# A change to a kernel

A Trainium2 kernel in raw Bass. Each change is traced through the code before it is run; then its result is given, and at the end why.

## The inputs

From the reference program:

~~~python
kernel_name = 'mk_xattn_seq_d1_seqx_r4_006ec0'
~~~

The reference program's inputs, by name, type and shape:

~~~text
x: float32 [16, 256, 256]
ctx_1024: float32 [16, 77, 256]
L0_xattn_W_qkv: float32 [768, 256]
L0_xattn_b_qkv: float32 [768]
L0_xattn_W_o: float32 [256, 256]
L0_xattn_b_o: float32 [256]
L0_xattn_ln_gamma: float32 [256]
L0_xattn_ln_beta: float32 [256]
~~~

## The kernel

This version passes the check below. Parts that the changes do not touch are left out, as marked.

~~~python
import math
from contextlib import ExitStack
import concourse.bass as bass
from concourse import mybir
F32 = mybir.dt.float32
F32R = mybir.dt.float32r
BF16 = mybir.dt.bfloat16
FP16 = mybir.dt.float16
I32 = mybir.dt.int32
U32 = mybir.dt.uint32
ALU = mybir.AluOpType
ACT = mybir.ActivationFunctionType
AX = mybir.AxisListType
B, SQ, D, SKV, H = 16, 256, 256, 77, 16
DK = D // H
P = 128
HALVES = 2
HH = H // HALVES
KC = D // P
QT = SQ // P
PAIR = 2 * SQ
PACKED = HH * SKV
TILES = -(-PACKED // P)
WIDE = TILES * P
UNITS = HALVES * TILES // 2
DMAX_HEADS = HH // 2
DMAX = QT * HALVES * 2
VW = DK + 1
VP = 3
GROUP = 4
GROUPS = B // GROUP
GK = GROUP * SKV
KSLOTS = 4
PSLOTS = 4
P32SLOTS = 2
MROWS = 32
LOW_TILES = 3
LN_EPS = 1e-5
SCALE = 1.0 / math.sqrt(DK)
EXP_SHIFT = 10 * math.log(2.0)
NEWTON = 3
LOOP_STEPS = 4
LOOPS = 2
LOOP_FIRST = 4
LAST_STEP = B + 2
CHAIN = 3 + 3 * NEWTON
def segments():
    out = []
    for t in range(TILES):
        for h in range(HH):
            a, b = max(P * t, SKV * h), min(P * (t + 1), SKV * (h + 1))
            if a < b:
                out.append((t, h, a - P * t, a - SKV * h, b - a, len(out)))
    return out
SEGMENTS = segments()
NSEG = len(SEGMENTS)
class Step:
    def __init__(self, first, i=None):
        self.first, self.i = first, i
        s = first
        self.scores = 0 <= s < B
        self.maxima = -1 <= s < B - 1
        self.output = 0 <= s - 1 < B
        self.norm = 0 <= s - 2 < B
        self.store = 0 <= s - 3 < B
        self.project_q = s % 2 == 0 and 0 <= s <= B - 4
        self.split_x = s % 2 == 1 and -1 <= s <= B - 5
        self.load_k = s % 2 == 0 and 2 <= s <= B - 4
    def lin(self, a, c, by=1):
        v = (a * self.first + c) // by
        return v if self.i is None else self.i * (a * LOOP_STEPS // by) + v
    def wait(self, eng, sem, a, c, by=1):
        if (a * self.first + c) // by > (0 if self.i is None else -1):
            eng.wait_ge(sem, self.lin(a, c, by))
    def batch(self, tensor, back, axis):
        if self.i is None:
            return tensor[self.first - back] if axis == 0 else tensor[:, self.first - back]
        at = bass.ds(self.lin(1, -back), 1)
        return (tensor[at].squeeze(0) if axis == 0 else tensor[:, at].squeeze(1))
def all_steps(eng, emit):
    for s in range(LOOP_FIRST):
        emit(Step(s))
    with eng.Fori(0, LOOPS) as i:
        for k in range(LOOP_STEPS):
            emit(Step(LOOP_FIRST + k, i))
    for s in range(LOOP_FIRST + LOOPS * LOOP_STEPS, LAST_STEP + 1):
        emit(Step(s))
def cross_attention_kernel(nc, xT, x, cT, wqT, wkT, wvT, woT, bias_cols, bias_rows, ident,
                           minus_low, minus_high, out):
    ctx = ExitStack()
    with ctx:
        def sb(name, shape, dt, stack=ctx):
            return stack.enter_context(nc.sbuf_tensor(name, shape, dt))
        def sem(name):
            return ctx.enter_context(nc.semaphore(name))
# ... lines 96 to 100 left out
        vblk_all = sb("vblk", [P, B * HALVES * NSEG * VP * VW], BF16)
        vblk = vblk_all[:].rearrange("p (b f n v w) -> p b f n v w", f=HALVES, n=NSEG, v=VP, w=VW)
        xT_raw = sb("xT_raw", [P, KC, PAIR], F32)
        xT_h, xT_l = sb("xT_h", [P, KC, PAIR], F32R), sb("xT_l", [P, KC, PAIR], F32R)
        q_low = [sb(f"q_low{n}", [P, HALVES, PAIR], F32R) for n in range(2)]
        q_high = [sb(f"q_high{n}", [P, HALVES, PAIR], F32R) for n in range(2)]
        q_lo = [sb(f"q_lo{n}", [P, HALVES, PAIR], F32R) for n in range(2)]
        ident_sb = sb("ident_sb", [P, P], F32)
        cols_sb = sb("cols_sb", [P, 3 * HALVES], F32)
        bq_sb, bk_sb, bv_sb = (cols_sb[:, HALVES * n:HALVES * (n + 1)] for n in range(3))
        rows_sb = sb("rows_sb", [P, 3 * D], F32)
        bo_sb, gamma_sb, beta_sb = (rows_sb[:, D * n:D * (n + 1)] for n in range(3))
        maxima = sb("maxima", [P, QT, MROWS], F32)
        shift = sb("shift", [P, 1], F32)
        recip = sb("recip", [P, QT, H], F32)
        stats = sb("stats", [P, QT, 6], F32)
        meanvar = sb("meanvar", [P, QT, 2], F32)
        rs_v, rs_y, rs_t = sb("rs_v", [P, QT], F32), sb("rs_y", [P, 2, QT], F32), sb("rs_t", [P, QT], F32)
        early = ExitStack()
        w_raw = sb("w_raw", [P, 4, KC, D], F32, early)
        wk_h, wk_l = sb("wk_h", [P, KC, D], F32R, early), sb("wk_l", [P, KC, D], F32R, early)
        wv_h, wv_l = sb("wv_h", [P, KC, D], F32R, early), sb("wv_l", [P, KC, D], F32R, early)
        c_raw = sb("c_raw", [P, 2, KC, GK], F32, early)
        c_h, c_l = sb("c_h", [P, 2, KC, GK], F32R, early), sb("c_l", [P, 2, KC, GK], F32R, early)
        vrest = sb("vrest", [SKV, 2, 2, D], F32, early)
        early.close()
        p32 = sb("p32", [P, P32SLOTS, 2, SQ], F32)
        p_h, p_l = sb("p_h", [P, PSLOTS, 2, SQ], FP16), sb("p_l", [P, PSLOTS, 2, SQ], FP16)
        ctx_n = sb("ctx_n", [P, QT, D], F32)
        ctx_h, ctx_l = sb("ctx_h", [P, HALVES, SQ], F32R), sb("ctx_l", [P, HALVES, SQ], F32R)
# ... lines 131 to 133 left out
        def bank(name, shape):
            return ctx.enter_context(nc.psum_tensor(name, shape, F32))
        ps_s = [bank(f"ps_s{n}", [P, 2, SQ]) for n in range(2)]
        ps_acc = [bank(f"ps_acc{n}", [P, 512]) for n in range(2)]
        ps_d = [bank(f"ps_d{n}", [P, 512]) for n in range(2)]
# ... lines 139 to 142 left out
        ld_xT = sem("ld_xT")
# ... lines 144 to 148 left out
        minus_set, shift_set = sem("minus_set"), sem("shift_set")
# ... lines 150 to 155 left out
        x_hi, x_lo = sem("x_hi"), sem("x_lo")
        pe_q, q_hi, q_lo_done = sem("pe_q"), sem("q_hi"), sem("q_lo_done")
        pe_d, max_done, pe_m, m_done = sem("pe_d"), sem("max_done"), sem("pe_m"), sem("m_done")
        pe_s, exp32, exp16, rest16 = sem("pe_s"), sem("exp32"), sem("exp16"), sem("rest16")
        pe_e, rec_done, norm_done = sem("pe_e"), sem("rec_done"), sem("norm_done")
# ... lines 161 to 165 left out
        xT_v = xT.rearrange("(k p) q -> p k q", p=P)
# ... lines 167 to 169 left out
        WK, WV, WQ, WO = range(4)
        split_w = {WK: (wk_h, wk_l), WQ: (wq_h, wq_l), WV: (wv_h, wv_l), WO: (wo_h, wo_l)}
        V_TASKS = B // 2
        low_rows, high_rows = slice(P - MROWS, P), slice(0, MROWS)
# ... lines 174 to 179 left out
        def _(sp):
            def load_weight(n, w):
                sp.dma_start(w_raw[:, n], w.rearrange("(k p) n -> p k n", p=P)).then_inc(ld_w[n], 16)
            def load_k(batch, slot):
                for h in range(HH):
                    rows = slice(DK * h, DK * (h + 1))
                    sp.dma_start(
                        kblk[rows, 2 * slot:2 * slot + 2, :, :, SKV * h:SKV * (h + 1)].rearrange("p b f l k -> p (b f l) k").bitcast(F32),
                        kT[rows, bass.ds(batch, 2)].rearrange("p b f l k -> p (b f l) k").bitcast(F32)).then_inc(ld_k[slot], 16)
            def load_v(part):
                sp.wait_ge(cleared_v, part + 1)
                for done in (v_hi, v_mid, v_low):
                    sp.wait_ge(done, V_TASKS // 2 * (part + 1))
                b0, b1 = HALVES * B // 2 * part, HALVES * B // 2 * (part + 1)
                src = vparts[:].rearrange("p b (f h) v w -> p (b f) h (v w)", h=HH)
                dst = vblk.rearrange("p b f n v w -> p (b f) n (v w)")
                for t, h, row, key, n, seg in SEGMENTS:
                    sp.dma_start(dst[row:row + n, b0:b1, seg], src[key:key + n, b0:b1, h]).then_inc(ld_v[part], 16)
            load_weight(WK, wkT)
            sp.dma_start(xT_raw[:], xT_v[:, :, 0:PAIR]).then_inc(ld_xT, 16)
            load_weight(WQ, wqT)
            load_weight(WV, wvT)
# ... lines 202 to 210 left out
            load_k(0, 0)
            sp.wait_ge(x_lo, 1)
            sp.wait_ge(x_hi, 1)
            sp.dma_start(xT_raw[:], xT_v[:, :, PAIR:2 * PAIR]).then_inc(ld_xT, 16)
            load_v(0)
            load_k(2, 1)
            def step(S):
                s = S.first
                if s == 1:
                    load_v(1)
                if S.split_x:
                    S.wait(sp, x_hi, 1, 3, by=2)
                    S.wait(sp, x_lo, 1, 3, by=2)
                    sp.dma_start(xT_raw[:], xT_v[:, :, bass.ds(S.lin(SQ, 3 * SQ), PAIR)]).then_inc(ld_xT, 16)
                if S.load_k:
                    if s == 2:
                        sp.wait_ge(k_hi, HALVES * GROUPS)
                        sp.wait_ge(k_lo, HALVES * GROUPS)
                    S.wait(sp, pe_s, UNITS, 0)
                    load_k(S.lin(1, 2), (s // 2 + 1) % 2)
                if S.scores:
                    if s == 0:
                        sp.wait_ge(pe_v, V_TASKS)
                        sp.wait_ge(pe_bo, 1)
                    S.wait(sp, y_done, 1, -1)
                    sp.dma_start(x_rows[:, s % 2], S.batch(x_v, 0, 0)).then_inc(ld_x[s % 2], 16)
                if S.store:
                    S.wait(sp, result_done, 1, -2)
                    sp.dma_start(S.batch(out_v, 3, 0), result[:, (s - 3) % 2]).then_inc(st_out[(s - 3) % 2], 16)
# ... lines 240 to 243 left out
        def _(pe):
            def mm(o, w, m, start, stop):
                return nc.tensor.matmul(o, w, m, start=start, stop=stop, skip_group_check=True)
            def three(o, w, m):
                terms = [(a, b, k) for k in range(KC) for a, b in ((0, 0), (0, 1), (1, 0))]
                for n, (a, b, k) in enumerate(terms):
                    ins = mm(o, w(a, k), m(b, k), n == 0, n == len(terms) - 1)
                return ins
            def project_k(g):
                pe.wait_ge(c_hi, g + 1)
                pe.wait_ge(c_lo, g + 1)
                for f in range(HALVES):
                    if g:
                        pe.wait_ge(k_hi, HALVES * (g - 1) + f + 1)
                        pe.wait_ge(k_lo, HALVES * (g - 1) + f + 1)
                    three(ps_x[f][:, 0:GK], lambda a, k: (wk_h, wk_l)[a][:, k, f * P:(f + 1) * P],
                          lambda b, k: (c_h, c_l)[b][:, g % 2, k, :]).then_inc(pe_k, 1)
            def project_v(g):
                for n in range(2):
                    if g:
                        pe.wait_ge(v_hi, 2 * g + n - 1)
                        pe.wait_ge(v_rest1, 2 * g + n - 1)
                    for j in range(2):
                        at = (2 * n + j) * SKV
                        ins = three(ps_acc[n][0:SKV, j * D:(j + 1) * D],
                                    lambda a, k: (c_h, c_l)[a][:, g % 2, k, at:at + SKV],
                                    lambda b, k: (wv_h, wv_l)[b][:, k, :])
                    ins.then_inc(pe_v, 1)
            def project_q(f):
                three(ps_x[f][:], lambda a, k: (wq_h, wq_l)[a][:, k, f * P:(f + 1) * P],
                      lambda b, k: (xT_h, xT_l)[b][:, k, :]).then_inc(pe_q, 1)
            pe.wait_ge(w_hi, 1)
            pe.wait_ge(w_lo, 1)
            project_k(0)
            pe.wait_ge(w_hi, 2)
            pe.wait_ge(w_lo, 2)
            pe.wait_ge(x_hi, 1)
            pe.wait_ge(x_lo, 1)
            for f in range(HALVES):
                pe.wait_ge(k_hi, f + 1)
# ... lines 284 to 288 left out
            def step(S):
                s = S.first
                nb = s + 1
                def max_bank(j):
                    return ps_d[((DMAX + 1) * nb + j) % 2]
                def max_scores(j):
                    t, f, n = j // 4, j // 2 % 2, j % 2
                    if j == 0:
                        if nb % 2 == 0:
                            S.wait(pe, ld_k[nb // 2 % 2], 16 * HH, 16 * HH * (5 - nb % 4), by=4)
                            S.wait(pe, q_hi, 1, 3)
                        S.wait(pe, max_done, DMAX, DMAX)
                    elif j == 1:
                        S.wait(pe, m_done, 1, 1)
                    else:
                        S.wait(pe, max_done, DMAX, DMAX + j - 1)
                    q0 = nb % 2 * SQ + t * P
                    mm(max_bank(j)[:, 0:DMAX_HEADS * SKV], q_low[nb // 2 % 2][:, f, q0:q0 + P],
                       kblk[:, nb % KSLOTS, f, 0, n * DMAX_HEADS * SKV:(n + 1) * DMAX_HEADS * SKV],
                       True, True).then_inc(pe_d, 1)
                def turn_maxima():
                    S.wait(pe, max_done, DMAX, 2 * DMAX)
                    for t in range(QT):
                        ins = nc.tensor.transpose(max_bank(DMAX)[0:MROWS, t * P:(t + 1) * P], maxima[:, t, :], ident_sb[:])
                    ins.then_inc(pe_m, 1)
                def score_tile(u, n):
                    f, t = divmod(2 * u + n, TILES)
                    if n == 0:
                        S.wait(pe, exp16, UNITS, u - 1)
                    if u == 0 and n == 0:
                        S.wait(pe, m_done, 1, 1)
                        S.wait(pe, q_lo_done, 1, 2 - s % 2)
                        if s == 0:
# ... lines 322 to 324 left out
                    q = (q_low if t < LOW_TILES else q_high)[s // 2 % 2][:, f, cols]
                    o = ps_s[(UNITS * s + u) % 2][:, n, :]
                    mm(o, kblk[:, s % KSLOTS, f, 0, tile], q, True, False)
                    mm(o, kblk[:, s % KSLOTS, f, 0, tile], q_lo[s // 2 % 2][:, f, cols], False, False)
                    ins = mm(o, kblk[:, s % KSLOTS, f, 1, tile], q, False, True)
                    if n == 1:
                        ins.then_inc(pe_s, 1)
                def weigh(u, n, back):
                    g = 2 * u + n
                    f, t = divmod(g, TILES)
                    slot = (UNITS * (s - back) + u) % PSLOTS
                    heads = [x[1] for x in SEGMENTS if x[0] == t]
                    s0 = [x[5] for x in SEGMENTS if x[0] == t][0]
                    h0 = f * HH + heads[0]
                    if n == 0:
                        S.wait(pe, exp16, UNITS, u + 1 - UNITS * back)
                        S.wait(pe, rest16, UNITS, u + 1 - UNITS * back)
                    if g == 0:
                        S.wait(pe, norm_done, QT, 0)
                        if s == LOOP_FIRST - 1:
                            pe.wait_ge(ld_v[1], 16 * NSEG)
                        if s == 0:
                            pe.wait_ge(ld_v[0], 16 * NSEG)
                            pe.wait_ge(v_rest1, V_TASKS)
                    for qt in range(QT):
                        o = ps_acc[qt][:, h0 * VW:(h0 + len(heads)) * VW].rearrange("p (n w) -> p n w", w=VW)
                        for j, (p, v) in enumerate(((p_h, 0), (p_h, 1), (p_h, 2), (p_l, 0), (p_l, 1))):
                            ins = mm(o, p[:, slot, n, qt * P:(qt + 1) * P],
                                     S.batch(vblk, back, 1)[:, f, s0:s0 + len(heads), v, :],
                                     g == 0 and j == 0, g == HALVES * TILES - 1 and j == 4)
                    if n == 1:
                        ins.then_inc(pe_e, 1)
                def turn_context():
                    S.wait(pe, norm_done, QT, 0)
                    if S.project_q:
                        S.wait(pe, q_hi, 1, 3)
                        S.wait(pe, q_lo_done, 1, 3)
                    else:
                        S.wait(pe, ctx_hi, 1, -1)
                        S.wait(pe, ctx_lo, 1, -1)
                    for f in range(HALVES):
                        for qt in range(QT):
                            ins = nc.tensor.transpose(ps_x[0][:, f * SQ + qt * P:f * SQ + (qt + 1) * P],
                                                      ctx_n[:, qt, f * P:(f + 1) * P], ident_sb[:])
                    ins.then_inc(pe_t, 1)
                def project_out():
# ... lines 371 to 385 left out
                def next_q(f):
                    if f == 0:
                        S.wait(pe, x_hi, 1, 4, by=2)
                        S.wait(pe, x_lo, 1, 4, by=2)
                        S.wait(pe, ctx_hi, 1, -1)
                        S.wait(pe, ctx_lo, 1, -1)
                        if s == 0:
                            pe.wait_ge(bo_done, 1)
                    else:
                        S.wait(pe, y_done, 1, -1)
                    project_q(f)
                tasks = {(0, 0): 0, (0, 2): 1, (1, 0): 2, (1, 1): 3, (1, 2): 4, (2, 0): 5, (2, 1): 6, (2, 2): 7,
                         (3, 3): DMAX}
                for u in range(UNITS):
                    for part in range(4):
                        if part < 2 and S.scores:
                            score_tile(u, part)
                        if part >= 2 and u < 2 and S.output:
                            weigh(u + 3, part - 2, 1)
                        if part >= 2 and u >= 2 and S.scores:
                            weigh(u - 2, part - 2, 0)
                        if (u, part) in tasks and S.maxima:
                            j = tasks[u, part]
                            max_scores(j) if j < DMAX else turn_maxima()
                    if u < 2 and S.project_q:
                        next_q(u)
# ... lines 412 to 434 left out
        def _(act):
            copy, add = ACT.Copy, ACT.Identity
            weights = list(split_w.items())
            def load_context(g):
                act.dma_start(c_raw[:, g % 2], cT_v[:, :, g * GK:(g + 1) * GK]).then_inc(ld_c[g % 2], 16)
            load_context(0)
            act.dma_start(cols_sb[:], bias_cols).then_inc(ld_cols, 16)
            load_context(1)
            def weight_hi(n):
                w, (hi, _) = weights[n]
                act.wait_ge(ld_w[w], 16)
                nc.scalar.activation(hi[:], w_raw[:, w], copy).then_inc(w_hi, 1)
            def context_hi(g):
                act.wait_ge(ld_c[g % 2], 16 * (g // 2 + 1))
                if g >= 2:
                    act.wait_ge(pe_v, 2 * (g - 1))
                nc.scalar.activation(c_h[:, g % 2], c_raw[:, g % 2], copy).then_inc(c_hi, 1)
            def key_hi(g):
                for f in range(HALVES):
                    act.wait_ge(pe_k, HALVES * g + f + 1)
                    nc.scalar.activation(kT[:, GROUP * g:GROUP * (g + 1), f, 0, :],
                                         ps_x[f][:, 0:GK].rearrange("p (b k) -> p b k", k=SKV), add,
                                         bias=bk_sb[:, f:f + 1]).then_inc(k_hi, 1)
            def value_part(v, part):
                return vparts[:, 2 * v:2 * v + 2, :, part, 0:DK].rearrange("p b h w -> p (b h) w")
            def value_hi(v):
                act.wait_ge(pe_v, v + 1)
                nc.scalar.activation(value_part(v, 0), ps_acc[v % 2][0:SKV, :].rearrange("p (n w) -> p n w", w=DK),
                                     copy).then_inc(v_hi, 1)
            def value_mid(v):
                act.wait_ge(v_rest1, v + 1)
                nc.scalar.activation(value_part(v, 1), vrest[:, v % 2].rearrange("p b (h w) -> p (b h) w", w=DK),
                                     copy).then_inc(v_mid, 1)
            def query_hi(f, slot):
                nc.scalar.activation(q_low[slot][:, f], ps_x[f][:], add, bias=bq_sb[:, f:f + 1])
                nc.scalar.activation(q_high[slot][:, f], ps_x[f][:], add, bias=bq_sb[:, f:f + 1]).then_inc(q_hi, 1)
            weight_hi(0)
            context_hi(0)
            weight_hi(1)
            act.wait_ge(ld_xT, 16)
            nc.scalar.activation(xT_h[:], xT_raw[:], copy).then_inc(x_hi, 1)
            act.wait_ge(ld_cols, 16)
            key_hi(0)
            weight_hi(2)
            for f in range(HALVES):
                act.wait_ge(pe_q, f + 1)
                query_hi(f, 0)
            context_hi(1)
            act.wait_ge(c_lo, 1)
            load_context(2)
            def step(S):
                s = S.first
                def exponentials(u):
                    S.wait(act, pe_s, UNITS, u + 1)
                    S.wait(act, rest16, UNITS, u + 1 - P32SLOTS)
                    S.wait(act, pe_e, UNITS, u + 1 - PSLOTS)
                    if s == 0 and u == 0:
                        act.wait_ge(pe_v, V_TASKS)
                        act.wait_ge(pe_bo, 1)
                        act.wait_ge(w_lo, 4)
                        act.wait_ge(v_low, V_TASKS)
                    n = UNITS * s + u
                    nc.scalar.activation(p32[:, n % P32SLOTS], ps_s[n % 2][:], ACT.Exp, scale=SCALE).then_inc(exp32, 1)
                    nc.scalar.activation(p_h[:, n % PSLOTS], ps_s[n % 2][:], ACT.Exp, scale=SCALE).then_inc(exp16, 1)
                for u in range(UNITS):
                    if S.scores:
                        exponentials(u)
                    if u < HALVES and S.project_q:
                        S.wait(act, pe_q, 1, 3 + u)
                        S.wait(act, pe_s, UNITS, 0)
                        query_hi(u, (s // 2 + 1) % 2)
                    if u == 2 and S.output:
                        S.wait(act, pe_t, 1, 0)
                        S.wait(act, pe_o, 1, -1)
                        nc.scalar.activation(ctx_h[:], ps_x[0][:].rearrange("p (f q) -> p f q", f=HALVES),
                                             copy).then_inc(ctx_hi, 1)
                    if u == 4 and S.maxima:
                        S.wait(act, pe_m, 1, 2)
                        if s == -1:
                            act.wait_ge(shift_set, 1)
                        nb = s + 1
                        cols = slice(nb % 2 * SQ, (nb % 2 + 1) * SQ)
                        m = ps_d[((DMAX + 1) * nb + DMAX) % 2][0:MROWS, 0:SQ].unsqueeze(1).broadcast_to([MROWS, HALVES, SQ])
                        nc.scalar.activation(q_low[nb // 2 % 2][low_rows, :, cols], m, add, bias=shift[low_rows, 0:1])
                        nc.scalar.activation(q_high[nb // 2 % 2][high_rows, :, cols], m, add,
                                             bias=shift[high_rows, 0:1]).then_inc(m_done, 1)
                if S.split_x:
                    S.wait(act, ld_xT, 8, 8 * 5)
                    S.wait(act, pe_q, 1, 3)
                    nc.scalar.activation(xT_h[:], xT_raw[:], copy).then_inc(x_hi, 1)
            def values(g):
                value_hi(2 * g)
                value_hi(2 * g + 1)
                value_mid(2 * g)
                value_mid(2 * g + 1)
            values(0)
            key_hi(1)
            context_hi(2)
            act.wait_ge(c_lo, 2)
            load_context(3)
            values(1)
# ... lines 536 to 544 left out
        def _(dve):
            weights = list(split_w.items())
            v_ = nc.vector
            def lo(out_, whole, hi):
                return v_.tensor_tensor(out_, whole, hi.bitcast(F32), ALU.subtract)
            def lo_biased(out_, whole, bias, hi):
                return v_.scalar_tensor_tensor(out_, whole, bias, hi.bitcast(F32), ALU.add, ALU.subtract)
            v_.memset(maxima[:], 0.0).then_inc(cleared_m, 1)
            v_.memset(shift[:], -EXP_SHIFT / SCALE).then_inc(shift_set, 1)
            def weight_lo(n):
                w, (hi, low) = weights[n]
                dve.wait_ge(w_hi, n + 1)
                lo(low[:], w_raw[:, w], hi[:]).then_inc(w_lo, 1)
            def context_lo(g):
                dve.wait_ge(c_hi, g + 1)
                lo(c_l[:, g % 2], c_raw[:, g % 2], c_h[:, g % 2]).then_inc(c_lo, 1)
            def key_lo(g):
                for f in range(HALVES):
                    dve.wait_ge(k_hi, HALVES * g + f + 1)
                    part = kT[:, GROUP * g:GROUP * (g + 1), f]
                    lo_biased(part[:, :, 1, :], ps_x[f][:, 0:GK].rearrange("p (b k) -> p b k", k=SKV),
                              bk_sb[:, f:f + 1], part[:, :, 0, :]).then_inc(k_lo, 1)
            def value_part(v, part):
                return vparts[:, 2 * v:2 * v + 2, :, part, 0:DK].rearrange("p b h w -> p (b h) w")
            def value_rest(v):
                dve.wait_ge(v_hi, v + 1)
                if v >= 2:
                    dve.wait_ge(v_low, v - 1)
                v_.tensor_tensor(vrest[:, v % 2].rearrange("p b (h w) -> p (b h) w", w=DK),
                                 ps_acc[v % 2][0:SKV, :].rearrange("p (n w) -> p n w", w=DK),
                                 value_part(v, 0), ALU.subtract).then_inc(v_rest1, 1)
            def value_low(v):
                dve.wait_ge(v_mid, v + 1)
                v_.tensor_tensor(value_part(v, 2), vrest[:, v % 2].rearrange("p b (h w) -> p (b h) w", w=DK),
                                 value_part(v, 1), ALU.subtract).then_inc(v_low, 1)
            def query_lo(f, slot):
                lo_biased(q_lo[slot][:, f], ps_x[f][:], bq_sb[:, f:f + 1], q_high[slot][:, f]).then_inc(q_lo_done, 1)
            weight_lo(0)
            context_lo(0)
            weight_lo(1)
            dve.wait_ge(x_hi, 1)
            lo(xT_l[:], xT_raw[:], xT_h[:]).then_inc(x_lo, 1)
            dve.wait_ge(ld_cols, 16)
            key_lo(0)
            weight_lo(2)
            for f in range(HALVES):
                dve.wait_ge(q_hi, f + 1)
                query_lo(f, 0)
            def step(S):
                s = S.first
                def max_of(j):
                    t, f, n = j // 4, j // 2 % 2, j % 2
                    S.wait(dve, pe_d, DMAX, DMAX + j + 1)
                    if j == 0:
                        S.wait(dve, pe_m, 1, 1)
                    h0 = f * HH + n * DMAX_HEADS
                    v_.tensor_reduce(maxima[:, t, h0:h0 + DMAX_HEADS],
                                     ps_d[((DMAX + 1) * (s + 1) + j) % 2][:, 0:DMAX_HEADS * SKV]
                                     .rearrange("p (h k) -> p h k", k=SKV), AX.X, ALU.max).then_inc(max_done, 1)
                def normalize(part):
                    acc = [ps_acc[t][:, 0:H * VW].rearrange("p (h w) -> p h w", w=VW) for t in range(QT)]
                    if part == 0:
                        S.wait(dve, pe_e, UNITS, 0)
                        for t in range(QT):
                            v_.reciprocal(recip[:, t], acc[t][:, :, DK]).then_inc(rec_done, 1)
                    else:
                        S.wait(dve, pe_t, 1, -1)
                        for t in range(QT):
                            S.wait(dve, rec_done, QT, t + 1 - QT)
                            v_.tensor_tensor(ctx_n[:, t].rearrange("p (h w) -> p h w", w=DK), acc[t][:, :, 0:DK],
                                             recip[:, t].unsqueeze(2).broadcast_to([P, H, DK]),
                                             ALU.mult).then_inc(norm_done, 1)
                def residual():
                    S.wait(dve, pe_o, 1, -1)
                    S.wait(dve, x_biased, 1, -1)
                    S.wait(dve, centred, QT, -2 * QT)
                    v_.tensor_tensor(y[:].rearrange("p t d -> p (t d)"), ps_x[1][:],
                                     x_rows[:, s % 2].rearrange("p t d -> p (t d)"), ALU.add).then_inc(y_done, 1)
                    S.wait(dve, y_done, 1, -1)
                def statistics(t):
                    v_.bn_stats(stats[:, t], y[:, t]).then_inc(stats_done, 1)
                def aggregate():
                    for t in range(QT):
                        v_.bn_aggr(meanvar[:, t], stats[:, t]).then_inc(var_done, 1)
                root = rs_y[:, s % 2]
                guess = [
# ... lines 631 to 639 left out
                chain = guess + NEWTON * newton_step
                def small(n):
                    if n == 0:
                        S.wait(dve, var_done, QT, -QT)
                    else:
                        S.wait(dve, newton, CHAIN, n - 2 * CHAIN)
                    if n == 2:
                        S.wait(dve, scaled, 1, -3)
                    chain[n]().then_inc(newton, 1)
                def centre():
                    o = s % 2
                    S.wait(dve, st_out[o], 8, -16 - 8 * o)
                    for t in range(QT):
                        v_.scalar_tensor_tensor(result[:, o, t], y[:, t], meanvar[:, t, 0:1], gamma_sb,
                                                ALU.subtract, ALU.mult).then_inc(centred, 1)
                def context_lo_part():
                    S.wait(dve, ctx_hi, 1, 0)
                    S.wait(dve, pe_o, 1, -1)
                    lo(ctx_l[:], ps_x[0][:].rearrange("p (f q) -> p f q", f=HALVES), ctx_h[:]).then_inc(ctx_lo, 1)
                def queries(f):
                    S.wait(dve, q_hi, 1, 3 + f)
                    query_lo(f, (s // 2 + 1) % 2)
                def when(on, *what):
                    if on:
                        for fn, *args in what:
                            fn(*args)
                when(S.maxima, (max_of, 0))
                when(S.norm, (residual,), (statistics, 0))
                when(S.maxima, (max_of, 1))
                when(S.norm, (statistics, 1))
                when(S.maxima, (max_of, 2))
                when(S.project_q, (queries, 0))
                if S.norm:
                    S.wait(dve, stats_done, QT, -QT)
                if S.maxima:
                    max_of(3)
                when(S.norm, (aggregate,))
                when(S.maxima, (max_of, 4))
                when(S.norm, (small, 0))
                when(S.output, (normalize, 0))
                when(S.norm, (small, 1))
                when(S.maxima, (max_of, 5))
                when(S.norm, (small, 2))
                when(S.project_q, (queries, 1))
                when(S.norm, (small, 3))
                when(S.output, (normalize, 1))
                when(S.norm, (small, 4))
                when(S.maxima, (max_of, 6))
                when(S.norm, (small, 5))
                when(S.norm, (centre,))
                when(S.norm, (small, 6))
                when(S.maxima, (max_of, 7))
                when(S.norm, (small, 7))
                when(S.output, (context_lo_part,))
                when(S.norm, *((small, n) for n in range(8, CHAIN)))
                if S.split_x:
                    S.wait(dve, x_hi, 1, 5, by=2)
                    S.wait(dve, pe_q, 1, 3)
                    lo(xT_l[:], xT_raw[:], xT_h[:]).then_inc(x_lo, 1)
            def values(g):
                value_rest(2 * g)
                value_rest(2 * g + 1)
                value_low(2 * g)
                value_low(2 * g + 1)
            dve.wait_ge(cleared_k, 1)
            dve.wait_ge(ld_minus, 32)
            v_.tensor_copy(kblk[low_rows, :, :, 1, 0:low_cols],
                           stage_low.unsqueeze(1).broadcast_to([MROWS, KSLOTS, HALVES, low_cols])).then_inc(minus_set, 1)
            v_.tensor_copy(kblk[high_rows, :, :, 1, low_cols:PACKED],
                           stage_high.unsqueeze(1).broadcast_to([MROWS, KSLOTS, HALVES, high_cols])).then_inc(minus_set, 1)
            context_lo(1)
            values(0)
# ... lines 712 to 722 left out
            dve.wait_ge(pe_bo, 1)
            v_.tensor_tensor(bo_sb, ps_x[0][:, 0:D], bo_sb, ALU.add).then_inc(bo_done, 1)
            all_steps(dve, step)
        @block.gpsimd
        def _(pool):
            g_ = nc.gpsimd
            g_.memset(kblk[:].bitcast(F32), 0.0).then_inc(cleared_k, 1)
            g_.memset(vparts[:, :, :, 0, DK:VW], 1.0).then_inc(cleared_parts, 1)
            g_.memset(vparts[:, :, :, 1:VP, DK:VW], 0.0).then_inc(cleared_parts, 1)
            words = vblk_all[:].bitcast(U32)
            staged = (B - 2) * v_batch // 2
# ... lines 734 to 736 left out
            def step(S):
                s = S.first
                for u in range(UNITS):
                    if S.scores:
                        n = UNITS * s + u
                        S.wait(pool, exp32, UNITS, u + 1)
                        S.wait(pool, exp16, UNITS, u + 1)
                        S.wait(pool, pe_e, UNITS, u + 1 - PSLOTS)
                        g_.tensor_tensor(p_l[:, n % PSLOTS], p32[:, n % P32SLOTS], p_h[:, n % PSLOTS],
                                         ALU.subtract).then_inc(rest16, 1)
                    if u in (2, 3) and S.store:
                        r = result[:, (s - 3) % 2]
                        if u == 2:
                            S.wait(pool, newton, CHAIN, -2 * CHAIN)
                            S.wait(pool, centred, QT, -2 * QT)
                            root = rs_y[:, (s - 3) % 2].unsqueeze(2).broadcast_to([P, QT, D])
                            g_.tensor_tensor(r, r, root, ALU.mult).then_inc(scaled, 1)
                        else:
                            S.wait(pool, scaled, 1, -2)
                            g_.tensor_tensor(r, r, beta_sb.unsqueeze(1).broadcast_to([P, QT, D]),
                                             ALU.add).then_inc(result_done, 1)
                    if u == 2 and S.scores:
                        xr = x_rows[:, s % 2]
                        S.wait(pool, ld_x[s % 2], 8, 16 - 8 * (s % 2))
                        if s == 0:
                            pool.wait_ge(bo_done, 1)
                        g_.tensor_tensor(xr, xr, bo_sb.unsqueeze(1).broadcast_to([P, QT, D]), ALU.add).then_inc(x_biased, 1)
            all_steps(pool, step)
def kernel(x, ctx_1024, L0_xattn_W_qkv, L0_xattn_b_qkv, L0_xattn_W_o, L0_xattn_b_o, L0_xattn_ln_gamma,
           L0_xattn_ln_beta):
    import numpy as np
# ... lines 768 to 776 left out
    cut = LOW_TILES * P
# ... lines 778 to 786 left out
    ins = [nc.dram_tensor(f"in_{k}", list(a.shape), F32, kind="ExternalInput").ap() for k, a in arrays.items()]
    out = nc.dram_tensor("out_dram", [B * SQ, D], F32, kind="ExternalOutput").ap()
# ... lines 789 to 792 left out
~~~

## The check

Each version is built for the chip and then run in the instruction-level simulator with its race detector on. The run must end, and the outputs must be finite and agree with the reference within bounds. A version can fail by a data race, a semaphore race, a deadlock, NaN or inf, wrong values, a read of memory that it has not written, or a refusal by the build. The simulator fills memory that was never written with NaN and refuses most reads of bytes that still belong to an earlier tile. The race detector takes semaphore waits and drains, with what follows from them, as order. Queue order serves between TensorE's matmuls and transposes, except in the row-tile case below; on another engine it does not order a compute instruction's write after an earlier compute instruction's read, whatever the distance. It also counts as data races, when nothing orders them, two engines on one PSUM bank and 32-partition quadrant, reads included; two matmuls from different row tiles of one tiling mode into one bank and quadrant; and two Pool instructions in which different Q7 cores both read or both write the same 16 partitions, the cores being counted from each operand's start partition. A wait on an engine's compute instruction covers its earlier compute instructions. Most reads of SBUF or PSUM bytes last written under another tensor's name are refused, padding included.

## Change 1, to the kernel above

~~~diff
--- before.py
+++ after.py
@@ -64,6 +64,7 @@
         self.norm = 0 <= s - 2 < B
         self.store = 0 <= s - 3 < B
         self.project_q = s % 2 == 0 and 0 <= s <= B - 4
+        self.load_x = s % 2 == 0 and 0 <= s <= B - 6
         self.split_x = s % 2 == 1 and -1 <= s <= B - 5
         self.load_k = s % 2 == 0 and 2 <= s <= B - 4
     def lin(self, a, c, by=1):
@@ -112,7 +113,7 @@
         bo_sb, gamma_sb, beta_sb = (rows_sb[:, D * n:D * (n + 1)] for n in range(3))
         maxima = sb("maxima", [P, QT, MROWS], F32)
         shift = sb("shift", [P, 1], F32)
-        recip = sb("recip", [P, QT, H], F32)
+        recip = sb("recip", [P, HALVES, QT, HH], F32)
         stats = sb("stats", [P, QT, 6], F32)
         meanvar = sb("meanvar", [P, QT, 2], F32)
         rs_v, rs_y, rs_t = sb("rs_v", [P, QT], F32), sb("rs_y", [P, 2, QT], F32), sb("rs_t", [P, QT], F32)
@@ -218,10 +219,10 @@
                 s = S.first
                 if s == 1:
                     load_v(1)
-                if S.split_x:
-                    S.wait(sp, x_hi, 1, 3, by=2)
-                    S.wait(sp, x_lo, 1, 3, by=2)
-                    sp.dma_start(xT_raw[:], xT_v[:, :, bass.ds(S.lin(SQ, 3 * SQ), PAIR)]).then_inc(ld_xT, 16)
+                if S.load_x:
+                    S.wait(sp, x_hi, 1, 4, by=2)
+                    S.wait(sp, x_lo, 1, 4, by=2)
+                    sp.dma_start(xT_raw[:], xT_v[:, :, bass.ds(S.lin(SQ, 4 * SQ), PAIR)]).then_inc(ld_xT, 16)
                 if S.load_k:
                     if s == 2:
                         sp.wait_ge(k_hi, HALVES * GROUPS)
@@ -335,27 +336,28 @@
                     slot = (UNITS * (s - back) + u) % PSLOTS
                     heads = [x[1] for x in SEGMENTS if x[0] == t]
                     s0 = [x[5] for x in SEGMENTS if x[0] == t][0]
-                    h0 = f * HH + heads[0]
                     if n == 0:
                         S.wait(pe, exp16, UNITS, u + 1 - UNITS * back)
                         S.wait(pe, rest16, UNITS, u + 1 - UNITS * back)
+                    if t == 0:
+                        S.wait(pe, norm_done, HALVES, f - HALVES * back)
                     if g == 0:
-                        S.wait(pe, norm_done, QT, 0)
                         if s == LOOP_FIRST - 1:
                             pe.wait_ge(ld_v[1], 16 * NSEG)
                         if s == 0:
                             pe.wait_ge(ld_v[0], 16 * NSEG)
                             pe.wait_ge(v_rest1, V_TASKS)
                     for qt in range(QT):
-                        o = ps_acc[qt][:, h0 * VW:(h0 + len(heads)) * VW].rearrange("p (n w) -> p n w", w=VW)
+                        at = (qt * HH + heads[0]) * VW
+                        o = ps_acc[f][:, at:at + len(heads) * VW].rearrange("p (n w) -> p n w", w=VW)
                         for j, (p, v) in enumerate(((p_h, 0), (p_h, 1), (p_h, 2), (p_l, 0), (p_l, 1))):
                             ins = mm(o, p[:, slot, n, qt * P:(qt + 1) * P],
                                      S.batch(vblk, back, 1)[:, f, s0:s0 + len(heads), v, :],
-                                     g == 0 and j == 0, g == HALVES * TILES - 1 and j == 4)
+                                     t == 0 and qt == 0 and j == 0, t == TILES - 1 and qt == QT - 1 and j == 4)
                     if n == 1:
                         ins.then_inc(pe_e, 1)
                 def turn_context():
-                    S.wait(pe, norm_done, QT, 0)
+                    S.wait(pe, norm_done, HALVES, 0)
                     if S.project_q:
                         S.wait(pe, q_hi, 1, 3)
                         S.wait(pe, q_lo_done, 1, 3)
@@ -394,7 +396,7 @@
                     else:
                         S.wait(pe, y_done, 1, -1)
                     project_q(f)
-                tasks = {(0, 0): 0, (0, 2): 1, (1, 0): 2, (1, 1): 3, (1, 2): 4, (2, 0): 5, (2, 1): 6, (2, 2): 7,
+                tasks = {(0, 0): 0, (0, 2): 1, (1, 0): 2, (1, 2): 3, (2, 0): 4, (2, 1): 5, (2, 3): 6, (3, 1): 7,
                          (3, 3): DMAX}
                 for u in range(UNITS):
                     for part in range(4):
@@ -496,32 +498,34 @@
                     n = UNITS * s + u
                     nc.scalar.activation(p32[:, n % P32SLOTS], ps_s[n % 2][:], ACT.Exp, scale=SCALE).then_inc(exp32, 1)
                     nc.scalar.activation(p_h[:, n % PSLOTS], ps_s[n % 2][:], ACT.Exp, scale=SCALE).then_inc(exp16, 1)
+                def write_maxima():
+                    S.wait(act, pe_m, 1, 2)
+                    if s == -1:
+                        act.wait_ge(shift_set, 1)
+                    nb = s + 1
+                    cols = slice(nb % 2 * SQ, (nb % 2 + 1) * SQ)
+                    m = ps_d[((DMAX + 1) * nb + DMAX) % 2][0:MROWS, 0:SQ].unsqueeze(1).broadcast_to([MROWS, HALVES, SQ])
+                    nc.scalar.activation(q_low[nb // 2 % 2][low_rows, :, cols], m, add, bias=shift[low_rows, 0:1])
+                    nc.scalar.activation(q_high[nb // 2 % 2][high_rows, :, cols], m, add,
+                                         bias=shift[high_rows, 0:1]).then_inc(m_done, 1)
                 for u in range(UNITS):
+                    if u == 4 and S.maxima:
+                        write_maxima()
                     if S.scores:
                         exponentials(u)
                     if u < HALVES and S.project_q:
                         S.wait(act, pe_q, 1, 3 + u)
                         S.wait(act, pe_s, UNITS, 0)
                         query_hi(u, (s // 2 + 1) % 2)
+                    if u == 0 and S.split_x:
+                        S.wait(act, ld_xT, 8, 8 * 5)
+                        S.wait(act, pe_q, 1, 3)
+                        nc.scalar.activation(xT_h[:], xT_raw[:], copy).then_inc(x_hi, 1)
                     if u == 2 and S.output:
                         S.wait(act, pe_t, 1, 0)
                         S.wait(act, pe_o, 1, -1)
                         nc.scalar.activation(ctx_h[:], ps_x[0][:].rearrange("p (f q) -> p f q", f=HALVES),
                                              copy).then_inc(ctx_hi, 1)
-                    if u == 4 and S.maxima:
-                        S.wait(act, pe_m, 1, 2)
-                        if s == -1:
-                            act.wait_ge(shift_set, 1)
-                        nb = s + 1
-                        cols = slice(nb % 2 * SQ, (nb % 2 + 1) * SQ)
-                        m = ps_d[((DMAX + 1) * nb + DMAX) % 2][0:MROWS, 0:SQ].unsqueeze(1).broadcast_to([MROWS, HALVES, SQ])
-                        nc.scalar.activation(q_low[nb // 2 % 2][low_rows, :, cols], m, add, bias=shift[low_rows, 0:1])
-                        nc.scalar.activation(q_high[nb // 2 % 2][high_rows, :, cols], m, add,
-                                             bias=shift[high_rows, 0:1]).then_inc(m_done, 1)
-                if S.split_x:
-                    S.wait(act, ld_xT, 8, 8 * 5)
-                    S.wait(act, pe_q, 1, 3)
-                    nc.scalar.activation(xT_h[:], xT_raw[:], copy).then_inc(x_hi, 1)
             def values(g):
                 value_hi(2 * g)
                 value_hi(2 * g + 1)
@@ -592,6 +596,8 @@
                 query_lo(f, 0)
             def step(S):
                 s = S.first
+                def accumulated(f):
+                    return ps_acc[f][:, 0:QT * HH * VW].rearrange("p (t h w) -> p t h w", t=QT, w=VW)
                 def max_of(j):
                     t, f, n = j // 4, j // 2 % 2, j % 2
                     S.wait(dve, pe_d, DMAX, DMAX + j + 1)
@@ -601,19 +607,17 @@
                     v_.tensor_reduce(maxima[:, t, h0:h0 + DMAX_HEADS],
                                      ps_d[((DMAX + 1) * (s + 1) + j) % 2][:, 0:DMAX_HEADS * SKV]
                                      .rearrange("p (h k) -> p h k", k=SKV), AX.X, ALU.max).then_inc(max_done, 1)
-                def normalize(part):
-                    acc = [ps_acc[t][:, 0:H * VW].rearrange("p (h w) -> p h w", w=VW) for t in range(QT)]
-                    if part == 0:
-                        S.wait(dve, pe_e, UNITS, 0)
-                        for t in range(QT):
-                            v_.reciprocal(recip[:, t], acc[t][:, :, DK]).then_inc(rec_done, 1)
-                    else:
+                def denominators(f):
+                    S.wait(dve, pe_e, UNITS, 0 if f else UNITS // 2 + 1 - UNITS)
+                    v_.reciprocal(recip[:, f], accumulated(f)[:, :, :, DK]).then_inc(rec_done, 1)
+                def normalize(f):
+                    S.wait(dve, rec_done, HALVES, f + 1 - HALVES)
+                    if f == 0:
                         S.wait(dve, pe_t, 1, -1)
-                        for t in range(QT):
-                            S.wait(dve, rec_done, QT, t + 1 - QT)
-                            v_.tensor_tensor(ctx_n[:, t].rearrange("p (h w) -> p h w", w=DK), acc[t][:, :, 0:DK],
-                                             recip[:, t].unsqueeze(2).broadcast_to([P, H, DK]),
-                                             ALU.mult).then_inc(norm_done, 1)
+                    v_.tensor_tensor(ctx_n[:, :, f * P:(f + 1) * P].rearrange("p t (h w) -> p t h w", w=DK),
+                                     accumulated(f)[:, :, :, 0:DK],
+                                     recip[:, f].unsqueeze(3).broadcast_to([P, QT, HH, DK]),
+                                     ALU.mult).then_inc(norm_done, 1)
                 def residual():
                     S.wait(dve, pe_o, 1, -1)
                     S.wait(dve, x_biased, 1, -1)
@@ -663,39 +667,40 @@
                     if on:
                         for fn, *args in what:
                             fn(*args)
+                when(S.output, (denominators, 0))
                 when(S.maxima, (max_of, 0))
-                when(S.norm, (residual,), (statistics, 0))
+                when(S.output, (normalize, 0))
+                when(S.norm, (residual,))
                 when(S.maxima, (max_of, 1))
+                when(S.norm, (statistics, 0))
+                when(S.maxima, (max_of, 2))
                 when(S.norm, (statistics, 1))
-                when(S.maxima, (max_of, 2))
                 when(S.project_q, (queries, 0))
                 if S.norm:
                     S.wait(dve, stats_done, QT, -QT)
-                if S.maxima:
-                    max_of(3)
+                when(S.maxima, (max_of, 3))
                 when(S.norm, (aggregate,))
-                when(S.maxima, (max_of, 4))
-                when(S.norm, (small, 0))
-                when(S.output, (normalize, 0))
-                when(S.norm, (small, 1))
-                when(S.maxima, (max_of, 5))
-                when(S.norm, (small, 2))
-                when(S.project_q, (queries, 1))
-                when(S.norm, (small, 3))
-                when(S.output, (normalize, 1))
-                when(S.norm, (small, 4))
-                when(S.maxima, (max_of, 6))
-                when(S.norm, (small, 5))
-                when(S.norm, (centre,))
-                when(S.norm, (small, 6))
-                when(S.maxima, (max_of, 7))
-                when(S.norm, (small, 7))
-                when(S.output, (context_lo_part,))
-                when(S.norm, *((small, n) for n in range(8, CHAIN)))
                 if S.split_x:
                     S.wait(dve, x_hi, 1, 5, by=2)
                     S.wait(dve, pe_q, 1, 3)
                     lo(xT_l[:], xT_raw[:], xT_h[:]).then_inc(x_lo, 1)
+                when(S.output, (denominators, 1))
+                when(S.norm, (small, 0))
+                when(S.output, (normalize, 1))
+                when(S.norm, (small, 1))
+                when(S.maxima, (max_of, 4))
+                when(S.norm, (small, 2))
+                when(S.project_q, (queries, 1))
+                when(S.norm, (small, 3))
+                when(S.maxima, (max_of, 5))
+                when(S.norm, (small, 4))
+                when(S.maxima, (max_of, 6))
+                when(S.norm, (small, 5))
+                when(S.output, (context_lo_part,))
+                when(S.norm, (small, 6))
+                when(S.maxima, (max_of, 7))
+                when(S.norm, (small, 7), (centre,), (small, 8))
+                when(S.norm, *((small, n) for n in range(9, CHAIN)))
             def values(g):
                 value_rest(2 * g)
                 value_rest(2 * g + 1)
@@ -744,9 +749,9 @@
                         S.wait(pool, pe_e, UNITS, u + 1 - PSLOTS)
                         g_.tensor_tensor(p_l[:, n % PSLOTS], p32[:, n % P32SLOTS], p_h[:, n % PSLOTS],
                                          ALU.subtract).then_inc(rest16, 1)
-                    if u in (2, 3) and S.store:
+                    if u in (1, 2) and S.store:
                         r = result[:, (s - 3) % 2]
-                        if u == 2:
+                        if u == 1:
                             S.wait(pool, newton, CHAIN, -2 * CHAIN)
                             S.wait(pool, centred, QT, -2 * QT)
                             root = rs_y[:, (s - 3) % 2].unsqueeze(2).broadcast_to([P, QT, D])
@@ -755,7 +760,7 @@
                             S.wait(pool, scaled, 1, -2)
                             g_.tensor_tensor(r, r, beta_sb.unsqueeze(1).broadcast_to([P, QT, D]),
                                              ALU.add).then_inc(result_done, 1)
-                    if u == 2 and S.scores:
+                    if u == 3 and S.scores:
                         xr = x_rows[:, s % 2]
                         S.wait(pool, ld_x[s % 2], 8, 16 - 8 * (s % 2))
                         if s == 0:
~~~

### Trace

1. Hunks in order.
 - `Step` gains `load_x`, true for even s from 0 to 10.
 - `recip` becomes `[P, HALVES, QT, HH]`, the same 32 floats per partition.
 - SP: the `xT_raw` load moves from odd s to even s, touching `x_hi`, `x_lo`, `ld_xT`.
 - PE `weigh`: `ps_acc` is indexed by f rather than qt, columns `(qt * HH + heads[0]) * VW`; the `norm_done` wait moves to `t == 0`; start and stop flags change.
 - PE `turn_context`: `norm_done` multiplier QT becomes HALVES (both 2).
 - PE `tasks`: max_scores 3 to 7 are placed later.
 - ACT: `write_maxima` goes before `exponentials(4)`; the x split goes to u == 0.
 - DVE: `accumulated`, `denominators(f)`, `normalize(f)` replace the per-qt forms (`pe_e`, `rec_done`, `pe_t`, `norm_done`); the step order is rearranged.
 - Pool: scaling moves to u 1, beta to u 2, the `x_rows` bias to u 3.

2. Constants. PACKED = 8*77 = 616, TILES = 5, UNITS = 2*5//2 = 5, DMAX = 8, VW = 17. The steps run 0 to 18, with 4 to 11 in the loop (firsts 4 to 7, two trips).

3. x load. Does each pair still arrive once? s=0 reads offset 4*256 = 1024 (batches 4, 5), and s=10 reads 14*256 (batches 14, 15). In the loop, firsts 4 and 6 cover 4, 6, 8, 10. The waits are (s+4)//2, so 2 at s=0 and 7 at s=10, matching the splits made at s-1. The split at s=1 waits for `ld_xT` 8+40 = 48: two prologue loads plus the s=0 load. At s=11 it waits for 128, which is eight loads. The counts agree, and `x_hi`/`x_lo` order both reads of `xT_raw` before the overwrite.

4. Can the ACT split at u == 0 overwrite `xT_h` too soon? At s=1 it waits `pe_q` >= 4; the prologue gives 2 and step 0 gives 3 and 4. At s=11 it waits for 14, reached by step 10. DVE's `xT_l` uses the same `pe_q` value. Where a step -1 is called lies in left-out lines; its split would need `pe_q` 2 and `ld_xT` 32, both available from printed prologues. No cycle shows here.

5. Accumulator geometry. Bank f holds QT*HH*VW = 272 fp32 columns, under 512. The start flag is true only for t=0, qt=0, j=0. By the Trainium skill's PSUM page, that clears the bank's written bits, so qt=1 columns overwrite on first touch and later accumulate. A head straddling two tiles accumulates in the same columns. For f=0 the tiles are g 0..4; for f=1 they are g 5..9. The arithmetic is consistent with `accumulated(f)` viewed as (t h w).

6. `pe_e` counts. `weigh(u, 1, ...)` increments after its n=1 matmuls, so batch b, unit u brings `pe_e` to 5b+u+1. Unit 2 covers g=4 (f=0, t=4) at n=0 and g=5 (f=1, t=0) at n=1. `denominators(0)` waits `UNITS // 2 + 1 - UNITS` = -2, so at step 1 it waits for 5-2 = 3, the increment of batch 0, unit 2. That is after bank 0 is finished, so the data order is right. `denominators(1)` waits for 5 at step 1, reached by `weigh(4, 1, 1)`.

7. `norm_done` counts. DVE handles batch s-1 at step s; `normalize(f)` for batch b brings the count to 2b+f+1. Thus batch 0 gives 1 (f=0) and 2 (f=1), both in DVE step 1.

8. What does the new wait ask? `if t == 0: S.wait(pe, norm_done, HALVES, f - HALVES * back)`.
 - g=0, f=0, back=0, step s: value 2s. At s=0 it is 0, and `Step.wait` skips it because 0 > 0 is false. At s=1 it is 2, supplied by batch 0's `normalize(1)`.
 - g=5 is u=2, n=1, from `if part >= 2 and u >= 2 and S.scores: weigh(u - 2, part - 2, 0)` at PE loop u=4, part 3, so back=0 and f=1: value 2s+1. At s=0 it is 1, and 1 > 0, so `wait_ge(norm_done, 1)` is issued.
 Reusing bank 1 for batch s only needs batch s-1, f=1, whose count is 2(s-1)+2 = 2s. The wait asks one more: batch s's own f=0 normalisation.

9. Can that count arrive while PE stands there? The first increment comes from `normalize(0)` at DVE step 1. It waits `rec_done` >= 2+0+1-2 = 1, made by `denominators(0)`. That waits `pe_e` >= 3. `pe_e` is 2 after batch 0's units 0 and 1. The third increment is `if n == 1: ins.then_inc(pe_e, 1)` in the very call `weigh(2, 1, 0)` that stands at the new wait, after its matmuls. PE holds back every later instruction behind that wait. So PE waits for DVE and DVE waits for PE.

10. Could another source satisfy it? The only printed increment of `norm_done` is in `normalize`. An extra increment in left-out prologue lines would have to exist in the passing version too. There, `turn_context` and `g == 0` wait for exactly QT*s, equal to the count after batch s-1; an extra one would let PE through before the second half was normalised. Could DVE reach `normalize(0)` another way? Its step 1 begins with `denominators(0)`, under `S.output`, true at s=1. No path goes round it.

11. Is PE certain to reach this point rather than fail earlier? At step 0 the max_scores at (1,2), (2,0), (2,1), (2,3), (3,1) wait `max_done` up to DMAX+j-1; DVE's step 0 runs max_of 0 to 7 with `queries(1)` after max_of(4). PE issues `next_q(1)` after max_scores(3), and ACT follows with `query_hi`. The ACT `write_maxima` at u=4 needs `pe_m` 2, issued by PE at (3,3), before the blocked point. Its columns 256:512 of slot 0 have had their max_scores reads finished by the earlier-ordered PE transpose.

12. Remaining places. Operands: `normalize` has shapes [P,2,8,16] for output, PSUM input and broadcast `recip`, with only one tensor from PSUM; the reciprocal is [P,2,8] on both sides. `ctx_n[:, :, f * P:(f + 1) * P]` covers heads 8f to 8f+7. Pool: the store part at step s waits `newton` CHAIN*(s-2), already complete at the end of DVE step s-1, and `x_rows` bias at u 3 keeps its `ld_x` wait. `centre` now follows `small 7`; `residual` of the next step still waits `centred`. None of these is met before step 0's stall.

13. Weighing. The off-by-one at g=5 closes a two-engine cycle in step 0 on every schedule: PE at `norm_done` >= 1, DVE at `pe_e` >= 3. No certain build refusal or race was found ahead of it. Parts of `score_tile` and `max_scores`' surroundings are left out, but they do not bear on this cycle. The forecast is a hang.

Verdict before the run: it deadlocks (chance of passing: 3 in 100).

### Result

The version deadlocked.

~~~text
DeadlockException: Deadlock detected!
simulate(): machine quiescent with 26 timeline(s) still parked — deadlock:
  core 0 I-124: parked on SemWait { wait: SyncWait { sync_type: semaphore, id: 139, ant_name: Some("x_hi"), wait_mode: sem_ge_imm, wait_value: Some(3), wait_reg: None }, receive_overhead_ns: 0 }
  core 0 I-3980: parked on SemWait { wait: SyncWait { sync_type: semaphore, id: 148, ant_name: Some("pe_s"), wait_mode: sem_ge_imm, wait_value: Some(6), wait_reg: None }, receive_overhead_ns: 4 }
  core 0 I-4572: parked on SemWait { wait: SyncWait { sync_type: semaphore, id: 152, ant_name: Some("pe_e"), wait_mode: sem_ge_imm, wait_value: Some(3), wait_reg: None }, receive_overhead_ns: 7 }
  core 0 I-5626: parked on SemWait { wait: SyncWait { sync_type: semaphore, id: 149, ant_name: Some("exp32"), wait_mode: sem_ge_imm, wait_value: Some(6), wait_reg: None }, receive_overhead_ns: 8 }
  core 0 I-747: parked on SemWait { wait: SyncWait { sync_type: semaphore, id: 154, ant_name: Some("norm_done"), wait_mode: sem_ge_imm, wait_value: Some(1), wait_reg: None }, receive_overhead_ns: 29 }
[cut]
~~~

## Trying a fix

Steps 8 and 9 found it: I-747 is PE at `norm_done` >= 1 before g=5 of batch 0, and I-4572 is DVE at `pe_e` >= 3 in `denominators(0)`. The repair must ask for batch s-1's same half, one count less for each f.

~~~diff
--- before.py
+++ after.py
@@ -341,5 +341,5 @@
                         S.wait(pe, rest16, UNITS, u + 1 - UNITS * back)
                     if t == 0:
-                        S.wait(pe, norm_done, HALVES, f - HALVES * back)
+                        S.wait(pe, norm_done, HALVES, f - 1 - HALVES * back)
                     if g == 0:
                         if s == LOOP_FIRST - 1:
~~~

Bank 0 now waits for 2s-1 and bank 1 for 2s, exactly batch s-1's `normalize(f)`. At step 0 both waits are skipped, so `pe_e` can reach 3. DVE may still read bank 1 while PE refills bank 0, but those are different banks. Reuse of `recip` stays ordered through `norm_done` and `pe_e`. The main risk is the left-out placement of `turn_context`, since `context_lo_part` now precedes `max_of(7)`; that likely fits. Chance of passing: 85 in 100.

The patched version passed the check.

The pass bears out the cause. At f=0 the wait for 2s could be met, by batch s-1's `normalize(1)`; only bank 1's wait for 2s+1 closed the cycle. So the try is too strict where it says that the repair must ask one count less for each f: the hang needs that only at f=1, and at f=0 it merely lets PE start sooner after the half it needs. No second fault appeared behind the hang, and the forecast's risk about `turn_context`, marked as likely because its call is left out, did not come about. The patch cures the fault. It adds no order, gives up no part of the change, and `weigh` holds the only wait with this slip in the printed lines. The patched version was not run on a chip.

## Why change 1 failed

The rule is in the code: bank f is free for batch s once batch s-1's half f is normalised, at count 2(s-1)+f+1, which is 2s-1 for f=0 and 2s for f=1. Before the change, a single wait for `QT`*s at g=0 covered both banks and asked only for the previous batch. The Trainium skill's page on debugging hangs names unsatisfiable waits as a cause; a chip would hang too (not run).

The trace in hindsight. The forecast was right, and steps 8 and 9 decided it; both hold. One remark is false: step 12 says that none of its places is met before step 0's stall, but Pool's `x_rows` bias at u 3 runs in step 0 and does not wait for the blocked PE instructions. Pool parked at `exp32` 6, its first wait of step 1, shows that it had passed that bias without a fault, so the forecast is untouched. Step 10 met the left-out lines with an argument from the passing version's QT*s waits, and the wait for 1 still parked in the message bears it out. Step 4 left the call of step -1 open because it lies in left-out lines; SP parked at `x_hi` 3, its step 2 wait, shows that it got past the step 0 wait for 2. The pass of the patched version bears out step 13, which found no certain race or build refusal ahead of the cycle.

To carry over. When one accumulator is split into halves that are released separately, recount each reuse wait so that it covers the previous batch's release of that half. Then check at batch 0 that it does not ask for a release that depends on increments issued after the wait.
